# A change to a kernel

A Trainium2 kernel in raw Bass. Each change is traced through the code before it is run; then its result is given, and at the end why.

## The inputs

From the reference program:

~~~python
kernel_name = 'mk_macaron_d1_jaxref_r8_ea4a94'
~~~

The reference program's inputs, by name, type and shape:

~~~text
L0_attn_x: float32 [4, 1024, 128]
L0_attn_w_down_q: float32 [64, 128]
L0_attn_w_down_kv: float32 [64, 128]
L0_attn_w_up_q: float32 [1024, 64]
L0_attn_w_up_k: float32 [1024, 64]
L0_attn_w_up_v: float32 [1024, 64]
L0_attn_w_out: float32 [128, 1024]
L0_attn_ln_scale: float32 [128]
L0_attn_ln_bias: float32 [128]
L0_ffn_Wg: float32 [8, 128, 128]
L0_ffn_Wu: float32 [8, 128, 128]
L0_ffn_Wd: float32 [8, 128, 128]
L0_ffn_Wr: float32 [128, 8]
L0_ffn_temperature: float32 [1]
~~~

## The kernel

This version passes the check below. Parts that the changes do not touch are left out, as marked.

~~~python
from contextlib import ExitStack
import numpy as np
import concourse.bass as bass
from concourse import mybir
F32 = mybir.dt.float32
F16 = mybir.dt.float16
ALU = mybir.AluOpType
ACT = mybir.ActivationFunctionType
AX = mybir.AxisListType
B, S, D = 4, 1024, 128
H, DH = 16, 64
E, I = 8, 128
P = 128
T = B * S
NT = T // P
NQ = T // 512
TB = S // P
PAIRS = H // 2
UNITS = B * PAIRS
GROUPS = UNITS // 2
HALF = H * DH // 2
EPS = 1e-5
ZONE_LOW = float(0.5 - np.log(4.0 / 3.0))
CENTER = float(1.0 / np.e)
Z_LOW = float(np.log(ZONE_LOW / (1.0 - ZONE_LOW)))
MAX_SCALE = 64.0
def rope_tables():
    inv_freq = 1.0 / 10000.0 ** (np.arange(0, DH, 2, dtype=np.float32) / DH)
    freqs = np.outer(np.arange(S, dtype=np.float32), inv_freq)
    cos = np.concatenate([np.cos(freqs), np.cos(freqs)], -1)[:, ::2]
    sin = np.concatenate([np.sin(freqs), np.sin(freqs)], -1)[:, ::2]
    return np.stack([np.tile(cos.T[:DH // 2], (4, 1)), np.tile(sin.T[:DH // 2], (4, 1))], 1).astype(np.float32)
def up_columns(wq, wk):
    four = np.stack([np.transpose(w)[:, i::2] for w in (wq, wk) for i in range(2)], 1)
    return np.concatenate([four, four], 0)
def build(nc, x, wg, wu, wd, wr, temp, wdq, wdkv, wup_in, wuv, wo, lns, lnb, rope, out):
    with ExitStack() as ctx:
        def sb(name, shape, dt=F32):
            return ctx.enter_context(nc.sbuf_tensor(name, shape, dt))
        def sem(name):
            return ctx.enter_context(nc.semaphore(name))
        ps = ctx.enter_context(nc.psum_tensor("ps", [P, 8, 512], F32))
        xg = sb("xg", [P, B + 2, TB, D])
        xs = xg[:, 1:B + 1].rearrange("p b t d -> p (b t) d")
        ident = sb("ident", [P, P])
        ident16 = sb("ident16", [P, P], F16)
        xt_hi = sb("xt_hi", [P, T], F16)
        xt_lo = sb("xt_lo", [P, T], F16)
        w_ffn = {n: (sb(n + "_hi", [P, E, P], F16), sb(n + "_lo", [P, E, P], F16)) for n in ("wg", "wu")}
        wd32 = sb("wd32", [P, E, P])
        wd_hi, wd_lo = sb("wd_hi", [P, E, P], F16), sb("wd_lo", [P, E, P], F16)
        wr_hi, wr_lo = sb("wr_hi", [P, E], F16), sb("wr_lo", [P, E], F16)
        rtemp = sb("rtemp", [P, 1])
        rev = sb("rev", [P, E])
        GT = (B + 2) * TB
        stat6 = sb("stat6", [P, GT, 6])
        m_dif = sb("mean_dif", [P, GT])
        tanh_bias = sb("tanh_bias", [P, 2])
        rstd, nmr, rstd2, rr, nmrr, rstd_1 = (
            sb(n, [P, GT]) for n in ("rstd", "minus_mean_rstd", "rstd2", "rstd_both", "minus_mean_both", "rstd_plus_1"))
        in_sbuf = sb("chain_temporaries", [P, 8, GT])
        in_psum = ps[:, 4, 0:8 * GT].rearrange("p (c n) -> p c n", c=8)
        cq_t, ckv_t = xt_hi, xt_lo
        CV = 2 * DH + 1
        cv_all = sb("cv_all", [P, NT, CV], F16)
        wc_hi = sb("wc_hi", [P, PAIRS, D], F16)
        wc_lo = sb("wc_lo", [P, PAIRS, D], F16)
        wup = sb("wup", [P, 4, 2, HALF], F16)
        wdn = sb("w_down_twice", [P, 2, 2, DH])
        lnsb = sb("lnsb", [P, 2])
        cs = sb("cs", [P, 2, S])
        big = 30 * 1024 - 800
        area = sb("area", [P, big])
        area_at = [0]
        def carve(n, dt=F32):
            words = n if dt is F32 else n // 2
            a = area[:, area_at[0]:area_at[0] + words]
            area_at[0] += words
            assert area_at[0] <= big, area_at
            return a if dt is F32 else a.bitcast(dt)
        FFN_WORDS, RING = 9 * 1024, 4
        area_at[0] = FFN_WORDS
        st = {n: carve(E * P) for n in ("wg", "wu")}
        st_up = carve(4 * HALF).rearrange("p (w n) -> p w n", w=4)
        st_v = carve(PAIRS * DH)
        st_o = carve(PAIRS * D)
        st_r = carve(E)
        staging_end = area_at[0]
        s_x = [sem(f"x_loaded_{n}") for n in range(B)]
        s_w = [sem(n + "_loaded") for n in ("wr", "wg", "wu", "wd")]
# ... lines 91 to 101 left out
            def load_x(c):
                sp.dma_start(xs[:, 8 * c:8 * c + 8, :], x_v[:, 8 * c:8 * c + 8, :]).then_inc(s_x[c], 16)
# ... lines 104 to 113 left out
        def load_scalar(act):
            act.dma_start(rtemp[:, 0:1], temp.rearrange("(p a) -> p a", a=1).broadcast_to([P, 1])).then_inc(s_small, 16)
            for r in range(2):
                act.dma_start(wdn[:, 0, r, :], wdq).then_inc(s_small, 16)
                act.dma_start(wdn[:, 1, r, :], wdkv).then_inc(s_small, 16)
            act.dma_start(lnsb[:, 0:1], lns.rearrange("(p a) -> p a", a=1)).then_inc(s_small, 16)
            act.dma_start(lnsb[:, 1:2], lnb.rearrange("(p a) -> p a", a=1)).then_inc(s_small, 16)
            act.dma_start(st_v.rearrange("p (j r) -> p j r", j=PAIRS), wuv.rearrange("(j p) r -> p j r", p=P)).then_inc(s_small, 16)
            act.dma_start(st_o.rearrange("p (j d) -> p j d", j=PAIRS), wo.rearrange("(j p) d -> p j d", p=P)).then_inc(s_small, 16)
        def high_half(act, n):
            src, hi, _ = split[n]
            act.wait_ge(s_w[n], 16)
            nc.scalar.copy(hi, src).then_inc(s_hi, 1)
        def low_halves(pool):
            for n, (src, hi, lo) in enumerate(split):
                pool.wait_ge(s_w[n], 16)
                pool.wait_ge(s_hi, n + 1)
                nc.gpsimd.tensor_tensor(lo, src, hi, ALU.subtract).then_inc(s_lo, 1)
        def identities(pool):
            nc.gpsimd.memset(ident[:], 0.0).then_inc(s_idz, 1)
            nc.gpsimd.memset(ident16[:], 0.0).then_inc(s_idz, 1)
            pool.wait_ge(s_idz, 2)
            for m in (ident, ident16):
                nc.gpsimd.affine_select(out=m[:], in_=m[:], compare_op=ALU.not_equal, fill=1.0, base=0,
                                        pattern=[[-1, P]], channel_multiplier=1).then_inc(s_id, 1)
            pool.wait_ge(s_id, 2)
            nc.gpsimd.memset(cv_all[:, :, DH:DH + 1], 1.0).then_inc(s_c0, 1)
        def constants(v):
            nc.vector.memset(tanh_bias[:, 0:1], (0.5 - CENTER) * 0.5 / 0.1).then_inc(s_c0, 1)
            nc.vector.memset(tanh_bias[:, 1:2], (0.5 - CENTER) * 0.5 / 0.3).then_inc(s_c0, 1)
            for e in range(E):
                nc.vector.memset(rev[:, e:e + 1], float(E - e)).then_inc(s_c0, 1)
            nc.vector.memset(xg[:, 0], 0.0).then_inc(s_c0, 1)
            nc.vector.memset(xg[:, B + 1], 0.0).then_inc(s_c0, 1)
            nc.vector.memset(mm[:], 0.0).then_inc(s_mmz, 1)
        def latent_out_product(pe):
            for g in range(2):
                for hh in range(2):
                    rows = slice(64 * hh, 64 * hh + 64)
                    for j in range(4 * g, 4 * g + 4):
                        last = nc.tensor.matmul(ps[rows, 6 + g, D * (j % 4):D * (j % 4) + D], st_v[rows, DH * j:DH * j + DH],
                                                st_o[rows, D * j:D * j + D], start=True, stop=True)
                last.then_inc(s_wc, 1)
        def latent_out_high(act, g):
            act.wait_ge(s_wc, g + 1)
            nc.scalar.copy(wc_hi[:, 4 * g:4 * g + 4, :], ps[:, 6 + g, :].rearrange("p (j d) -> p j d", d=D)).then_inc(s_wch, 1)
        def latent_out_low(v, g):
            v.wait_ge(s_wch, g + 1)
            nc.vector.tensor_tensor(wc_lo[:, 4 * g:4 * g + 4, :], ps[:, 6 + g, :].rearrange("p (j d) -> p j d", d=D),
                                    wc_hi[:, 4 * g:4 * g + 4, :], ALU.subtract).then_inc(s_wcr, 1)
        def up_high(act, w):
            act.wait_ge(s_up, 16)
            nc.scalar.copy(wup[:, w, 0, :], st_up[:, w, :]).then_inc(s_uph, 1)
        def down_high(act, n):
            act.wait_ge(s_w[3], 16)
            nc.scalar.copy(wd_hi[:, 4 * n:4 * n + 4, :], wd32[:, 4 * n:4 * n + 4, :]).then_inc(s_wdh, 1)
        def down_low(pool, n):
            pool.wait_ge(s_wdh, n + 1)
            part = slice(4 * n, 4 * n + 4)
            nc.gpsimd.tensor_tensor(wd_lo[:, part, :], wd32[:, part, :], wd_hi[:, part, :], ALU.subtract).then_inc(s_wdl, 1)
        def up_low(pool, n):
            pool.wait_ge(s_uph, n + 1)
            nc.gpsimd.tensor_tensor(wup[:, n, 1, :], st_up[:, n, :], wup[:, n, 0, :], ALU.subtract).then_inc(s_upl, 1)
        def inverse_root(link, v_eps, minus_half, root, tmp, result):
            i32 = mybir.dt.int32
            link(lambda: nc.vector.tensor_scalar(root.bitcast(i32), v_eps.bitcast(i32), -0.5, float(0x5F3759DF), ALU.mult, ALU.add))
            link(lambda: nc.vector.tensor_scalar(minus_half, v_eps, -0.5, None, ALU.mult), 2)
            for n in range(3):
                link(lambda: nc.vector.tensor_tensor(tmp, minus_half, root, ALU.mult))
                link(lambda: nc.vector.tensor_tensor(tmp, tmp, root, ALU.mult))
                link(lambda n=n: nc.vector.scalar_tensor_tensor(result if n == 2 else root, tmp, 1.5, root, ALU.add, ALU.mult))
        def chain(v, s, base):
            at = [0]
            def link(make, back=1):
                done = base + (at[0] + 1 - back)
                if done > 0:
                    v.wait_ge(s, done)
                make().then_inc(s, 1)
                at[0] += 1
            return link, at
        def norm(v, g, groups, s_chain, base, s_done, home, twice=False):
            link, at = chain(v, s_chain, base)
            at_g = slice(g * TB, (g + groups) * TB)
            rt, nm, rt2, both, nmb, plus1, md = (t[:, at_g] for t in (rstd, nmr, rstd2, rr, nmrr, rstd_1, m_dif))
            ms, vs, md_, m_, var_, v_e, m_h, tm = (home[:, c, at_g] for c in range(8))
            m_e = stat6[:, at_g, 1]
            def stats(n):
                xj = xg[:, g + n // TB, n % TB, :]
                at[0] += 1
                nc.vector.bn_stats(stat6[:, g * TB + n, :], xj).then_inc(s_chain, 1)
            made = []
            def do(make, back=1):
                made.append(lambda: link(make, back))
            do(lambda: nc.vector.tensor_reduce(ms, stat6[:, at_g, 1:5:3], AX.X, ALU.add))
            do(lambda: nc.vector.tensor_reduce(vs, stat6[:, at_g, 2:6:3], AX.X, ALU.add), 2)
            do(lambda: nc.vector.scalar_tensor_tensor(md, m_e, 2.0, ms, ALU.mult, ALU.subtract), 2)
            do(lambda: nc.vector.scalar_tensor_tensor(md_, m_e, 2.0, ms, ALU.mult, ALU.subtract), 3)
            do(lambda: nc.vector.tensor_scalar(m_, ms, 0.5, None, ALU.mult), 4)
            do(lambda: nc.vector.scalar_tensor_tensor(md, md_, 0.25, md, ALU.mult, ALU.mult), 2)
            do(lambda: nc.vector.scalar_tensor_tensor(var_, vs, 1.0 / D, md, ALU.mult, ALU.add))
            do(lambda: nc.vector.tensor_scalar(v_e, var_, EPS, None, ALU.add))
            inverse_root(do, v_e, m_h, rt, tm, rt)
            if twice:
                do(lambda: nc.vector.tensor_tensor(v_e, var_, rt, ALU.mult))
                do(lambda: nc.vector.tensor_tensor(v_e, v_e, rt, ALU.mult))
                do(lambda: nc.vector.tensor_scalar(v_e, v_e, EPS, None, ALU.add))
                inverse_root(do, v_e, m_h, rt2, tm, var_)
                do(lambda: nc.vector.tensor_tensor(both, var_, rt, ALU.mult))
                do(lambda: nc.vector.scalar_tensor_tensor(nmb, m_, -1.0, both, ALU.mult, ALU.mult))
            count = TB * groups + len(made)
            def last():
                assert at[0] == count, at
                v.wait_ge(s_chain, base + count)
                if twice:
                    nc.vector.tensor_scalar(plus1, rt, 1.0, None, ALU.add)
                nc.vector.scalar_tensor_tensor(nm, m_, -1.0, rt, ALU.mult, ALU.mult).then_inc(s_done, 1)
            return [lambda n=n: stats(n) for n in range(TB * groups)] + made + [last], base + count
        area_at[0] = 0
        qk = {n: carve(4 * S, F16).rearrange("p (u h n) -> p u h n", u=2, h=2) for n in ("Q1", "K1")}
# ... lines 233 to 237 left out
        def clear(v, n):
            if n > 8:
                v.wait_ge(s_qz, 8)
                nc.vector.memset(qk["K2"][64:65, (n - 9) // 2, (n - 9) % 2, :], -MAX_SCALE).then_inc(s_qz, 1)
                return
            if n < 8:
                t_ = qk[("Q2", "K2")[n // 4]][:, (n // 2) % 2, n % 2, :]
            else:
                t_ = cx
            nc.vector.memset(t_, 0.0).then_inc(s_qz, 1)
# ... lines 248 to 262 left out
        rsum = carve(4)
        mm = sb("max_columns", [P, 2, P])
        s_mf, s_mr = sem("misc_filled"), sem("misc_read")
        s_rc, s_rh, s_rl = sem("rotated_sum"), sem("rotated_hi"), sem("rotated_lo")
# ... lines 267 to 272 left out
        def ffn(name, at):
# ... lines 274 to 284 left out
            def temporaries(p):
                bank, small = (6, ps[:, 7, 256:256 + 3 * TB]) if p == 0 and not first else (5, ps[:, 4, 8 * GT:8 * GT + 3 * TB])
                parts = ps[:, bank, :].rearrange("p (c n) -> p c n", n=TB * E)
                return (parts[:, 0:2, :], parts[:, 2:4, :], *(parts[:, c, :].rearrange("p (t e) -> p t e", e=E) for c in range(4, 8)),
                        *(small[:, TB * c:TB * c + TB] for c in range(3)))
# ... lines 290 to 302 left out
            w_out = nc.dram_tensor(name + "_w_rows_in_dram", (B, E, S), F32).ap()
# ... lines 304 to 309 left out
            def low_by_pool(i):
                return i % 16 in (6, 8, 10) and i < 16 * B - 1
            def low_ready(i):
                mine = sum(low_by_pool(n) for n in range(i + 1))
                return (s_hlp, mine) if low_by_pool(i) else (s_hl, i + 1 - mine)
            s_y = sem(name + "_y_added")
            (g_hi, g_lo), (u_hi, u_lo) = (w_ffn[n] for n in ("wg", "wu"))
            ROUTE_LINKS, WC_AT = 25, 14
# ... lines 318 to 320 left out
            def transposed(p, a):
                return 6 if first and p == 0 and a == 1 else 5 if not first and p > 0 else 7
            def turns(body):
                for t in range(B):
                    body(t, t == B - 1)
            def sync(sp):
                o_v = out.rearrange("(n p) d -> p n d", p=P)
                def weights_to_all(i, t, k):
                    if k == 0:
                        sp.wait_ge(s_wo, 16 * (t + 1))
                    if i < by_product:
                        return
                    if i >= RING:
                        sp.wait_ge(s_gw, i - (RING - 1))
                    row = w_out[t, k % E, 512 * (k // E):512 * (k // E) + 512].unsqueeze(0)
                    sp.dma_start(w_all[:, i % RING, :], row.broadcast_to([P, 512])).then_inc(s_wa[i % RING], 16)
                def rows_out(t):
                    sp.wait_ge(s_wt, t + 1)
                    sp.dma_start(w_out[t].rearrange("e (n q) -> (e n) q", q=P), w_rows[0:E * TB, t % 2, :]).then_inc(s_wo, 16)
                def write_out(n0, n1, added):
                    sp.wait_ge(s_y, added)
                    sp.dma_start(o_v[:, n0:n1, :], xs[:, n0:n1, :]).then_inc(s_out, 16)
                def turn(t, last):
                    for k in range(16):
                        weights_to_all(t * 16 + k, t, k)
                        if not last and k == (15 if first else 15):
                            rows_out(t + 1)
                        if not first and t > 0 and k == 8:
                            write_out(TB * (t - 1), TB * t, 2 * t + 1)
                def end():
                    if first:
                        sp.wait_ge(s_rope, 16)
                    else:
                        write_out(TB * (B - 1), TB * (B - 1) + 4, 2 * B)
                        write_out(TB * (B - 1) + 4, TB * B, 2 * B + 1)
                        sp.wait_ge(s_out, (B + 1) * 16)
                start = [lambda: load_sync(sp)] if first else []
                return start + [lambda: rows_out(0)], [lambda: turns(turn), end]
            def tensor(pe, early=()):
                def transpose(p, a):
                    pe.wait_ge(s_xn, 2 * p + (a + 1))
                    if a == 1 and not (first and p == 0):
                        pe.wait_ge(s_xlo, 2 * p + 1)
                    elif first and p > 0:
                        pe.wait_ge(s_y, 2 * p - 1)
                    elif p > 0:
                        pe.wait_ge(s_wt, p)
                    for j in range(4):
                        last = nc.tensor.transpose(ps[:, transposed(p, a), P * j:P * j + P], xn[:, a, j, :], ident[:])
                    last.then_inc(s_xT, 1)
                def router(p):
                    pe.wait_ge(s_xlo, 2 * p + 2)
                    if not first and p > 0:
                        pe.wait_ge(s_y, 2 * p - 1)
                    for j in range(TB):
                        cols = bass.ds(p * S + P * j, P)
                        for k, (a, b) in enumerate(((xt_hi, wr_hi), (xt_hi, wr_lo), (xt_lo, wr_hi))):
                            last = nc.tensor.matmul(ps[:, 7, E * j:E * j + E], a[:, cols], b[:],
                                                    start=(j == 0 and k == 0), stop=(k == 2), skip_group_check=True)
                    last.then_inc(s_z, 1)
                def weight_rows(p):
                    pe.wait_ge(s_routed, p + 1)
                    if first and p > 0:
                        pe.wait_ge(s_y, 2 * p)
                    nc.tensor.transpose(ps[0:E * TB, 6 if first or p == 0 else 5, 0:P], w_by_expert.rearrange("p e t -> p (e t)"), ident[:]).then_inc(s_wr, 1)
                def row_on_all(k):
                    if k == 0:
                        pe.wait_ge(s_wt, 1)
                    for j in range(4):
                        one = ident[0:E * TB, TB * k + j:TB * k + j + 1].broadcast_to([E * TB, P])
                        last = nc.tensor.matmul(ps[:, row_bank[k], P * j:P * j + P], one, w_rows[0:E * TB, 0, :],
                                                start=(j == 0), stop=True, skip_group_check=True)
                    last.then_inc(s_row, 1)
                def gate_up(i, t, k):
                    e, b = k % E, k % 2
                    cols = bass.ds(t * S + 512 * (k // E), 512)
                    for w_h, w_l, bank, read, done in ((g_hi, g_lo, 0, s_si, s_g), (u_hi, u_lo, 2, s_hw, s_u)):
                        if not (t == 0 and k < 2):
                            pe.wait_ge(read, i - 1)
                        o = ps[:, bank + b, :]
                        nc.tensor.matmul(o, w_h[:, e, :], xt_hi[:, cols], start=True, stop=False)
                        nc.tensor.matmul(o, w_h[:, e, :], xt_lo[:, cols], start=False, stop=False)
                        nc.tensor.matmul(o, w_l[:, e, :], xt_hi[:, cols], start=False, stop=True).then_inc(done, 1)
                def down(i, t, k, last_turn):
                    e, b = k % E, k % 2
# ... lines 406 to 417 left out
                    for j in range(4):
                        o, tokens = ps[:, 6 + k // E, P * j:P * j + P], slice(P * j, P * j + P)
                        if first:
                            last = nc.tensor.matmul(o, hw[:, b, tokens], wd32[:, e, :], start=(e == 0 and j == 0), stop=(e == E - 1),
                                                    skip_group_check=True)
                        else:
                            nc.tensor.matmul(o, hw_hi[:, i % 3, tokens], wd_hi[:, e, :], start=(e == 0 and j == 0), stop=False,
                                             skip_group_check=True)
                            nc.tensor.matmul(o, hw_hi[:, i % 3, tokens], wd_lo[:, e, :], start=False, stop=False, skip_group_check=True)
                            last = nc.tensor.matmul(o, hw_lo[:, i % 3, tokens], wd_hi[:, e, :], start=False, stop=(e == E - 1),
                                                    skip_group_check=True)
                    last.then_inc(s_dn, 1)
                def turn(t, last):
# ... lines 431 to 454 left out
                    if last and not first:
                        down(t * 16 + 14, t, 14, True)
                        down(t * 16 + 15, t, 15, True)
                if first:
                    def weights_ready(n):
                        pe.wait_ge(s_lo, n)
                    def product():
                        pe.wait_ge(s_small, 144)
                        pe.wait_ge(s_xlo, 2)
                        pe.wait_ge(s_zr, 1)
                        latent_out_product(pe)
                    def banks_ready():
                        pe.wait_ge(s_wcr, 2)
                        pe.wait_ge(s_w[3], 16)
# ... lines 469 to 477 left out
                def normed(p, a):
                    act.wait_ge(s_rstd, min(p + 1, 3) if first else 1 + p // 3)
                    if p > 0:
                        act.wait_ge(s_xT, 2 * p + (a - 1))
                    for j in range(4):
                        n = 4 * a + j
                        xj = xg[:, bass.ds(p + 1, 1), n, :].rearrange("p b d -> p (b d)")
                        at_n = bass.ds((p + 1) * TB + n, 1)
                        last = nc.scalar.activation(xn[:, a, j, :], xj, ACT.Identity, scale=rstd[:, at_n], bias=nmr[:, at_n])
                    last.then_inc(s_xn, 1)
                def hi(p, a):
                    act.wait_ge(s_xT, 2 * p + (a + 1))
                    nc.scalar.copy(xt_hi[:, bass.ds(p * S + 512 * a, 512)], ps[:, transposed(p, a), :]).then_inc(s_xhi, 1)
                def tanh_z(p):
                    act.wait_ge(s_zr, p + 1)
                    nc.scalar.activation(th, z, ACT.Tanh, scale=0.5).then_inc(s_th, 1)
                def tanh_dist(p):
                    act.wait_ge(s_th, p + 1)
                    th_ = th.rearrange("p t e -> p (t e)")
                    for m, width in enumerate((0.1, 0.3)):
                        nc.scalar.activation(t01[:, m], th_, ACT.Tanh, scale=0.5 * 0.5 / width,
                                             bias=tanh_bias[:, m:m + 1]).then_inc(s_tt, 1)
                    act.wait_ge(s_tt, 2 * p + 2)
                    nc.scalar.activation(temporaries(p)[0], t01, ACT.Abs, scale=0.5).then_inc(s_ex, 1)
                def rows(p):
                    act.wait_ge(s_wr, p + 1)
                    nc.scalar.copy(w_rows[0:E * TB, p % 2, :], ps[0:E * TB, 6 if first or p == 0 else 5, 0:P]).then_inc(s_wt, 1)
                def silu(i, t, k):
                    act.wait_ge(s_g, i + 1)
                    if i >= 2:
                        act.wait_ge(s_gw, i - 1)
                    nc.scalar.activation(gate[:, k % 2, :], ps[:, k % 2, :], ACT.Silu).then_inc(s_si, 1)
# ... lines 510 to 537 left out
                def half_normed():
                    act.wait_ge(s_xn, 1)
                    act.wait_ge(s_xnd, 1)
                    act.sem_inc(s_xn, 1)
                def tanhs():
                    tanh_z(0)
                    tanh_dist(0)
# ... lines 545 to 578 left out
            def vector(v):
                def lo(p, a):
                    v.wait_ge(s_xhi, 2 * p + (a + 1))
                    cols = bass.ds(p * S + 512 * a, 512)
                    nc.vector.tensor_tensor(xt_lo[:, cols], ps[:, transposed(p, a), :], xt_hi[:, cols], ALU.subtract).then_inc(s_xlo, 1)
                def logits(p):
                    v.wait_ge(s_z, p + 1)
                    nc.vector.tensor_scalar(z, ps[:, 7, 0:TB * E].rearrange("p (t e) -> p t e", e=E), rtemp[:, 0:1],
                                            None, ALU.mult).then_inc(s_zr, 1)
                def wide(t):
                    return t.unsqueeze(2).broadcast_to([P, TB, E])
                def flat(t):
                    return t.rearrange("p t e -> p (t e)")
# ... lines 592 to 599 left out
                    def do(make, back=1):
                        parts.append(lambda: link(make, back))
# ... lines 602 to 628 left out
                    def normalized():
                        assert at[0] == ROUTE_LINKS, at
                        v.wait_ge(s_rc, p * ROUTE_LINKS + ROUTE_LINKS)
                        tt(w_by_expert.rearrange("p e t -> p t e"), w, wide(r7), ALU.mult).then_inc(s_routed, 1)
                    return parts + [normalized]
                def add_y(t, a):
                    v.wait_ge(s_dn, t * 16 + (10 if a == 0 else 2))
                    xq = xg[:, bass.ds(t + (1 - a), 1), 4 * a:4 * a + 4, :].rearrange("p b t d -> p (b t) d")
                    y_ = ps[:, 6 + a, :].rearrange("p (t d) -> p t d", d=D)
                    nc.vector.scalar_tensor_tensor(xq, y_, 0.5, xq, ALU.mult, ALU.add).then_inc(s_y, 1)
                norm_at = [0]
                def low_half(i):
                    v.wait_ge(s_hh, i + 1)
                    if i > 0:
                        v.wait_ge(s_dn, i)
                    nc.vector.tensor_tensor(hw_lo[:, i % 3, :], hw[:, i % 2, :], hw_hi[:, i % 3, :], ALU.subtract).then_inc(s_hl, 1)
                def weighted_here(k):
                    v.wait_ge(s_si, k + 1)
                    v.wait_ge(s_row, k + 1)
                    nc.vector.tensor_tensor(gw[:, k, :], gate[:, k, :], ps[:, row_bank[k], :], ALU.mult).then_inc(s_gw, 1)
                def turn(t, last):
# ... lines 650 to 652 left out
                    if not last:
# ... lines 654 to 657 left out
                        if t == 0:
                            jobs.append((norm(v, *((3, 2) if first else (4, 1)), s_ch, norm_at[0], s_rstd, in_psum)[0],
                                         {0: 4, 2: 4, 3: 4, 4: 4, 5: 4, 11: 5, 12: 5, 13: 5, 14: 5}))
                        for parts, n_after in jobs:
# ... lines 662 to 666 left out
                    if first and t >= 2:
                        parts, an_at[0] = norm(v, *((1, 2) if t == 2 else (3, 1)), s_an, an_at[0], s_ann, in_psum, True)
                        parts[0] = lambda stats=parts[0]: (v.wait_ge(s_y, 2 * t + 1), stats())
                        for k in range(1, 16):
# ... lines 671 to 699 left out
                def rest():
                    turns(turn)
                    if not first:
                        low_half(16 * B - 1)
                    add_y(B, 1)
                if not first:
                    parts, norm_at[0] = norm(v, 1, 3, s_ch, 0, s_rstd, ps[:, 6, 0:8 * GT].rearrange("p (c n) -> p c n", c=8))
                    return parts + [lambda: lo(0, 0), lambda: lo(0, 1), lambda: logits(0)] + route(0), [rest]
                def normed_here():
                    v.wait_ge(s_rstd, 1)
                    for n in range(4, TB):
                        at_n = slice(TB + n, TB + n + 1)
                        last = nc.vector.tensor_scalar(xn[:, 1, n - 4, :], xg[:, 1, n, :], rstd[:, at_n], nmr[:, at_n], ALU.mult, ALU.add)
                    last.then_inc(s_xnd, 1)
                def start():
                    constants(v)
                    v.wait_ge(s_x[0], 16)
                    parts, at_ = norm(v, 1, 1, s_ch, 0, s_rstd, in_psum)
                    for f in parts:
                        f()
# ... lines 720 to 727 left out
                    v.wait_ge(s_c0, 13)
                    norm_parts, norm_at[0] = norm(v, 2, 1, s_ch, at_, s_rstd, in_psum)
                    route_parts = route(0)
                    for f in norm_parts[:TB]:
                        f()
                    for n, f in enumerate(route_parts):
# ... lines 734 to 736 left out
                    latent_out_low(v, 1)
                    for f in norm_parts[TB:]:
                        f()
                    for c in (2, 3):
                        v.wait_ge(s_x[c], 16)
                return [start], [rest]
            return (sync, tensor, scalar, gpsimd, vector), (s_si, s_hw, s_y)
        s_out = sem("out_written")
        s_an, s_ann = sem("attention_norm_chain"), sem("attention_norms")
        an_at = [0]
        (first_sync, first_tensor, first_scalar, first_gpsimd, first_vector), (s_si1, s_hw1, s_y1) = ffn("f1", 0)
        s_yr, s_yn, s_yT = sem("y_residual"), sem("yn_done"), sem("yT_done")
        s_h32 = sem("h32_done")
        s_lat, s_lhi, s_llo = sem("latents_product"), sem("latents_hi"), sem("latents_lo")
        spare = p_lo.rearrange("p s n -> p (s n)").bitcast(F32)
        yn = spare[:, 0:1024].rearrange("p (s j d) -> p s j d", s=2, j=4)
        h32 = spare[:, 1024:2048].rearrange("p (s n) -> p s n", s=2)
        SUMS, CASTS, LOWS = {1: (6, 1), 7: (7, 0), 9: (7, 1), 15: (8, 0)}, {2: 6, 10: 7}, {3: (6, 0), 5: (6, 1), 11: (7, 0), 13: (7, 1)}
        CHUNKS = 4 * GROUPS
        STEPS = 16
        def tiles(kind, off, hd, *span):
            return [(kind, off, hd, i) for i in range(*span)]
        letters = {"a": tiles("A", 0, 1, 10, 16), "b": tiles("A", 1, 0, 16), "c": tiles("A", 1, 1, 10),
                   "r": [("R", n, 0, i) for n in (7, 8) for i in range(2)],
                   "T": tiles("OT", -1, 0, 2), "P": tiles("OP", -1, 0, 2), "m": tiles("M", 0, 1, 1), "n": tiles("M", 1, 0, 1)}
        of_letter = {c: list(tiles_) for c, tiles_ in letters.items()}
        pe_order = ("axapayq apxaqay xTpqym pTxqryb xybpq rpbxqy bxPbpyqbP xpbybq bxbybpq bxbypbq bxcybpq pxncqcy rxcypq pcrxyq cxcpqy xcpcqcy").split()
        dve_order = ("aaaL aSCaa TtLm Ttrb bL rbS bPbLbPC bb bbb LbbSb bCcbL ncc rc LcrS cc LCccc").split()
        plan = {s: [letters[c].pop(0) for c in step if c not in "xypq"] for s, step in enumerate(pe_order)}
        assert not any(letters.values())
        letters = {"r": [("R", n, 0, i) for n in range(7) for i in range(2)], "a": tiles("A", 0, 0, 16), "m": tiles("M", 0, 0, 1),
                   "b": tiles("A", 0, 1, 10)}
        pe_start = "trrlrrrrtrtrltrrrlrtlataaablaaaaaaaabtalralababmbbbrbSbb"
        dve_start = "lrrlrrrrNNrrrrNrlNlraaalabaaaaaaaablalraababmbbblrbbb"
        act_start = "nfnnhfhncxfcfnchfxxcnhfnxhnxxhfxcxfhhc"
        pool_start = "ssoossssooossooossssoooos"
        before = [letters[c].pop(0) for c in pe_start if c in letters]
        assert not any(letters.values())
        read_before = {item: n + 1 for n, item in enumerate(before)}
        after = [("OT", -1, 0, 0), ("OT", -1, 0, 1), ("OP", -1, 0, 0), ("OP", -1, 0, 1)]
        def items(s, left):
            u = UNITS - 1 - left
            return [i for i in plan[s] if (2 * u + i[1] < CHUNKS if i[0] == "R" else i[1] <= left)]
        def read_by(item, left):
            return [i for s in range(STEPS) for i in items(s, left)].index(item) + 1
        def buffer_of(c):
            return ((c // 4) % 2, 2)[(c // 2) % 2], slice(512 * (c % 2), 512 * (c % 2) + 512)
        def rotation_read(c):
            if c < 7:
                return read_before[("R", c, 0, 1)]
            u = (c - 7) // 2
            n = len(before) + sum(len(items(s, UNITS - 1 - v)) for v in range(u) for s in range(STEPS))
            return n + read_by(("R", c - 2 * u, 0, 1), UNITS - 1 - u)
        def run_units(prologue, unit):
            prologue()
            n = len(before)
            for u in range(UNITS):
                left = UNITS - 1 - u
                unit(u, u % 2, left, n, n % 2)
                n += sum(len(items(s, left)) for s in range(STEPS))
            return n
        (sync, tensor, scalar, gpsimd, vector), _ = ffn("f2", ra_at)
        LATE_PE, LATE_ACT = {7: 2, 8: 1, 14: 1}, {6: 2, 7: 1, 8: 1, 9: 1, 14: 1}
        EARLY_DVE = {s: 1 for s in range(4, 16)}
        LATE_DVE = {1: 4, 2: 14, 3: 2, 6: 1, 8: 1, 9: 4, 10: 6, 11: 4, 12: 2, 13: 4, 14: 7}
        with nc.Block() as block:
            @block.tensor
            def _(pe):
                late, second = tensor(pe)
                def misc(item, u, k, n, par, ot_read=None):
# ... lines 807 to 811 left out
                    if kind == "R":
# ... lines 813 to 818 left out
                        src = (cq_t, ckv_t)[kind_][:, t0:t0 + 512]
                        nc.tensor.matmul(bank, wup[:, which, 0, j0:j0 + P], src, start=True, stop=False)
                        last = nc.tensor.matmul(bank, wup[:, which, 1, j0:j0 + P], src, start=False, stop=True)
                    elif kind == "A":
                        if i == 0:
# ... lines 824 to 826 left out
                        last = nc.tensor.matmul(bank, qk["Q1"][:, slot, hd, P * qt:P * qt + P],
                                                qk["K1"][:, slot, hd, 512 * kh:512 * kh + 512], start=True, stop=True)
                    elif kind == "M":
                        pe.wait_ge(s_mm, w * 2 + (hd + 1))
# ... lines 831 to 835 left out
                    else:
                        pe.wait_ge(s_oh, u * 2 + (i + 1))
                        pe.wait_ge(s_mr, ot_read[i])
                        for t in range(4):
                            a = [c_[:, 4 * i + t, :] for c_ in (cxt_hi, cxt_lo)]
                            for m, (x_, y_) in enumerate(((0, 0), (0, 1), (1, 0))):
                                last = nc.tensor.matmul(bank[:, P * t:P * t + P], a[x_], (wc_hi, wc_lo)[y_][:, w % PAIRS, :],
                                                        start=(t == 0 and m == 0), stop=(m == 2), skip_group_check=True)
                    last.then_inc(s_mf, 1)
                def scores(u, k, s, kk):
                    hd, qh, kt = s // 8, (s // 4) % 2, 2 * (s % 4) + kk
                    if s % 8 == 0 and kk == 0:
                        pe.wait_ge(s_mrow, (u * 2 + (hd + 2)) * 16)
                    o = ps[:, 2 * (s % 2) + kk, :]
                    keys, qs = slice(P * kt, P * kt + P), slice(512 * qh, 512 * qh + 512)
                    nc.tensor.matmul(o, qk["K1"][:, k, hd, keys], qk["Q1"][:, k, hd, qs], start=True, stop=False)
                    return nc.tensor.matmul(o, qk["K2"][:, k, hd, keys], qk["Q2"][:, k, hd, qs], start=False, stop=True)
                def pv(u, k, s, kk):
                    kt = 2 * (s % 4) + kk
                    g = u * STEPS + s
                    latents = cv_all[:, (u // PAIRS) * TB + kt, :]
                    if kk == 0:
                        if s % 4 == 0:
                            pe.wait_ge(s_cx, u * 4 + (s // 4 + 1))
                        if g % 2 == 1:
                            pe.wait_ge(s_pd, (g + 1) // 2)
                        pe.wait_ge(s_pp, g + 1)
                    for j in range(4):
                        c = 512 * kk + P * j
                        o = ps[:, 4 + (s // 4) % 2, (DH + 1) * j:(DH + 1) * (j + 1)]
                        first = kt == 0 and j == 0
                        nc.tensor.matmul(o, p_hi[:, s % 4, c:c + P], latents[:, 0:DH + 1], start=first, stop=False,
                                         skip_group_check=True)
                        nc.tensor.matmul(o[:, 0:DH], p_hi[:, s % 4, c:c + P], latents[:, DH + 1:CV], start=False,
                                         stop=False, skip_group_check=True)
                        last = nc.tensor.matmul(o, p_lo[:, s % 4, c:c + P], latents[:, 0:DH + 1], start=False,
                                                stop=(kt == 7), skip_group_check=True)
                    return last
                def transposes(q):
                    pe.wait_ge(s_yn, q + 1)
                    if q >= 1:
                        pe.wait_ge(s_h32, q)
                    for j in range(4):
                        last = nc.tensor.transpose(ps[:, 0, P * j:P * j + P], yn[:, q % 2, j, :], ident[:])
                    last.then_inc(s_yT, 1)
                def latents(q):
                    pe.wait_ge(s_h32, q + 1)
                    if q >= 2:
                        pe.wait_ge(s_llo, 3 * (q - 1))
                    for k in range(2):
                        nc.tensor.matmul(ps[:, 2 + 2 * k + q % 2, :], wdn[:, k].rearrange("p r n -> p (r n)"), h32[:, q % 2, :],
                                         start=True, stop=True).then_inc(s_lat, 1)
                    if q >= 1:
                        pe.wait_ge(s_llo, 3 * q)
                    for j in range(4):
                        last = nc.tensor.matmul(ps[:, 1, DH * j:DH * j + DH], h32[:, q % 2, P * j:P * j + P], wdn[:, 1, 0, :],
                                                start=(j == 0), stop=True, skip_group_check=True)
                    last.then_inc(s_lat, 1)
                def transposes_early():
                    pe.wait_ge(s_si1, 16 * B - 1)
                    transposes(0)
                def latents_early():
                    pe.wait_ge(s_hw1, 16 * B - 1)
                    pe.wait_ge(s_si1, 16 * B)
                    pe.wait_ge(s_ann, 2)
                    latents(0)
                for part in sum(first_tensor(pe, (transposes_early, latents_early)), []):
                    part()
                def prologue():
                    todo, qt, ql = list(before), 1, 1
                    pe.wait_ge(s_y1, 2 * B + 1)
                    pe.wait_ge(s_uph, 4)
                    pe.wait_ge(s_upl, 4)
                    for c in pe_start:
                        if c == "t":
                            transposes(qt)
                            qt += 1
                        elif c == "l":
                            latents(ql)
# ... lines 915 to 931 left out
                            def first_half(t=t, v_=v_, k_=k_, g=g):
                                pe.wait_ge(s_e16, g + 1)
                                pe.wait_ge(s_e32, g + 1)
                                scores(v_, k_, t, t % 2)
                            def second_half(t=t, v_=v_, k_=k_, g=g):
                                if t % 2:
                                    pe.wait_ge(s_pd, (g + 1) // 2)
                                scores(v_, k_, t, 1 - t % 2).then_inc(s_s, 1)
# ... lines 940 to 969 left out
            def _(v):
# ... lines 971 to 973 left out
                def misc(item, u, k, n, par):
# ... lines 975 to 996 left out
                    elif kind == "OT":
                        c_ = slice(4 * i, 4 * i + 4)
                        nc.vector.tensor_copy(cxt_hi[:, c_, :], bank.rearrange("p (t n) -> p t n", t=4)).then_inc(s_oh, 1)
                    else:
                        grp = (u + (off + PAIRS)) // PAIRS
                        xo = xg[:, bass.ds(grp, 1), 4 * i:4 * i + 4, :].rearrange("p b t d -> p (b t) d")
                        nc.vector.tensor_tensor(xo, xo, bank.rearrange("p (t d) -> p t d", d=D), ALU.add).then_inc(s_mr, 1)
                def context_low(item, u, par):
                    i = item[3]
                    c_ = slice(4 * i, 4 * i + 4)
                    v.wait_ge(s_oh, u * 2 + (i + 1))
                    nc.vector.tensor_tensor(cxt_lo[:, c_, :], ps[:, 6 + par, :].rearrange("p (t n) -> p t n", t=4), cxt_hi[:, c_, :],
                                            ALU.subtract).then_inc(s_mr, 1)
                def low(g, s):
                    v.wait_ge(s_ea, (g + 1) // 2)
                    v.wait_ge(s_e16, g + 1)
                    nc.vector.tensor_tensor(p_lo[:, s % 4, 0:512], ps[:, 2, :], p_hi[:, s % 4, 0:512],
                                            ALU.subtract).then_inc(s_pd, 1)
                def latents_low(q):
                    cols = slice(512 * q, 512 * q + 512)
                    for k, dst in enumerate((cq_t, ckv_t)):
                        v.wait_ge(s_lhi, 3 * q + k + 1)
                        nc.vector.tensor_tensor(dst[64:128, cols], ps[64:128, 2 + 2 * k + q % 2, :], dst[64:128, cols],
                                                ALU.subtract).then_inc(s_llo, 1)
                    v.wait_ge(s_lhi, 3 * q + 3)
                    cvt = cv_all[:, 4 * q:4 * q + 4, :]
                    both = ps[:, 1, 0:256].rearrange("p (t r) -> p t r", r=DH)
                    nc.vector.tensor_tensor(cvt[:, :, DH + 1:CV], both, cvt[:, :, 0:DH], ALU.subtract).then_inc(s_llo, 1)
                def prologue():
                    v.sem_inc(s_cx, 2)
                    v.wait_ge(s_y1, 2 * B + 1)
                    v.wait_ge(s_rope, 16)
                    norm_parts = norm(v, B, 1, s_an, an_at[0], s_ann, in_sbuf, True)[0]
                    todo, ql = list(before), 0
                    for c in dve_start:
                        if c == "N":
                            for part in norm_parts[:11]:
                                part()
                            del norm_parts[:11]
                        elif c == "l":
                            latents_low(ql)
                            ql += 1
                        else:
                            n = len(before) - len(todo)
                            misc(todo.pop(0), 0, 0, n, n % 2)
                    assert not todo and ql == NQ and not norm_parts
                def row_sums(u, grp):
                    o = ps[:, 4 + grp % 2, 0:4 * (DH + 1)].rearrange("p (t r) -> p t r", r=DH + 1)
                    v.wait_ge(s_pv, u * STEPS + (4 * grp + 4))
                    v.wait_ge(s_cx, u * 4 + (grp + 2))
                    nc.vector.reciprocal(rsum, o[:, :, DH]).then_inc(s_rs, 1)
                def context(u, grp):
                    hd, qh = grp // 2, grp % 2
                    o = ps[:, 4 + grp % 2, 0:4 * (DH + 1)].rearrange("p (t r) -> p t r", r=DH + 1)
                    v.wait_ge(s_rs, u * 4 + (grp + 1))
                    nc.vector.tensor_tensor(cx[:, 4 * qh:4 * qh + 4, DH * hd:DH * hd + DH], o[:, :, 0:DH],
                                            rsum.unsqueeze(2).broadcast_to([P, 4, DH]), ALU.mult).then_inc(s_cx, 1)
                def unit(u, k, left, n, par):
                    for s in range(STEPS):
                        todo = items(s, left)
                        grp = (u, s // 4 - 1) if s > 3 else (u - 1, 3)
                        for c in dve_order[s]:
# ... lines 1059 to 1092 left out
            def _(act):
# ... lines 1094 to 1096 left out
                def exps(g, s):
                    act.wait_ge(s_s, g + 1)
                    if g > 3:
                        act.wait_ge(s_pv, g - 3)
                    sc = ps[:, 2 * (s % 2):2 * (s % 2) + 2, :].rearrange("p b n -> p (b n)")
                    nc.scalar.activation(p_hi[:, s % 4, :], sc, ACT.Exp, scale=0.125).then_inc(s_e16, 1)
                    if s % 2 == 0:
                        nc.scalar.activation(p32_even[:, (s // 2) % 2, :], sc, ACT.Exp, scale=0.125).then_inc(s_e32, 1)
                    else:
                        nc.scalar.activation(p32_odd[:, (s // 2) % 2, :], ps[:, 3, :], ACT.Exp, scale=0.125).then_inc(s_e32, 1)
                        act.wait_ge(s_e16, g + 1)
                        nc.scalar.activation(ps[:, 2, :], ps[:, 2, :], ACT.Exp, scale=0.125).then_inc(s_ea, 1)
                def rot_hi(c):
                    act.wait_ge(s_rc, 2 * (c + 1))
                    group, kind = c // 4, (c // 2) % 2
                    if kind == 0 and group >= 2:
                        for done in s_sq[0] + s_sq[1]:
                            act.wait_ge(done, (group - 1) * 48)
                    if kind == 1 and group >= 1:
                        for done in s_sk[0] + s_sk[1]:
                            act.wait_ge(done, group * 48)
                    b_, h_ = buffer_of(c)
                    nc.scalar.copy(r_hi[:, b_, :, h_], rc[:, c % 2]).then_inc(s_rh, 1)
                def normed(q):
                    if q >= 2:
                        act.wait_ge(s_yT, q - 1)
                    if q % 2 == 0 and q != 2:
                        act.wait_ge(s_ann, max(1, q // 2))
                    for j in range(4):
                        n = 4 * q + j
                        last = nc.scalar.activation(yn[:, q % 2, j, :], xs[:, n, :], ACT.Identity,
                                                    scale=rr[:, TB + n:TB + n + 1], bias=nmrr[:, TB + n:TB + n + 1])
                    last.then_inc(s_yn, 1)
                def residual(q):
                    act.wait_ge(s_yn, q + 1)
                    for n in range(4 * q, 4 * q + 4):
                        nc.scalar.activation(xs[:, n, :], xs[:, n, :], ACT.Identity, scale=rstd_1[:, TB + n:TB + n + 1],
                                             bias=nmr[:, TB + n:TB + n + 1]).then_inc(s_yr, 1)
                def affine(q):
                    act.wait_ge(s_yT, q + 1)
                    if q >= 2:
                        act.wait_ge(s_lat, 3 * (q - 1))
                    nc.scalar.activation(h32[:, q % 2, :], ps[:, 0, :], ACT.Identity, scale=lnsb[:, 0:1],
                                         bias=lnsb[:, 1:2]).then_inc(s_h32, 1)
                def latents_high(q):
                    cols = slice(512 * q, 512 * q + 512)
                    for k, dst in enumerate((cq_t, ckv_t)):
                        act.wait_ge(s_lat, 3 * q + k + 1)
                        nc.scalar.copy(dst[:, cols], ps[:, 2 + 2 * k + q % 2, :]).then_inc(s_lhi, 1)
                    act.wait_ge(s_lat, 3 * q + 3)
                    both = ps[:, 1, 0:256].rearrange("p (t r) -> p t r", r=DH)
                    nc.scalar.copy(cv_all[:, 4 * q:4 * q + 4, 0:DH], both).then_inc(s_lhi, 1)
                def prologue():
                    act.wait_ge(s_small, 144)
                    done = dict.fromkeys("nxfhc", 0)
                    for c in act_start:
                        {"n": normed, "x": residual, "f": affine, "h": latents_high, "c": rot_hi}[c](done[c])
                        done[c] += 1
                    assert [done[c] for c in "nxfhc"] == [NQ, NQ, NQ, NQ, 6]
                    exps(0, 0)
                def unit(u, k, left, n, par):
                    for s in range(STEPS):
                        if s + 1 < STEPS or left >= 1:
                            exps(u * STEPS + (s + 1), (s + 1) % STEPS)
                        if s in CASTS and 2 * u + CASTS[s] < CHUNKS:
                            rot_hi(2 * u + CASTS[s])
                        if left == 0:
                            for _ in range(LATE_ACT.get(s, 0)):
                                late.pop(0)()
# ... lines 1166 to 1173 left out
                def low(g, s):
                    pool.wait_ge(s_e32, g + 1)
                    pool.wait_ge(s_e16, g + 1)
                    c0, src = (512, p32_odd) if s % 2 else (0, p32_even)
                    nc.gpsimd.tensor_tensor(p_lo[:, s % 4, c0:], src[:, (s // 2) % 2, :], p_hi[:, s % 4, c0:],
                                            ALU.subtract).then_inc(s_pp, 1)
                def rot_sum(c, i):
                    pool.wait_ge(s_mr, rotation_read(c))
                    if c >= 2:
                        pool.wait_ge(s_rl, 2 * (c - 1))
                    nc.gpsimd.tensor_tensor(rc[:, c % 2, i, :], ra[:, c % 2, i, :], rb[:, c % 2, i, :],
                                            (ALU.subtract, ALU.add)[i]).then_inc(s_rc, 1)
                def rot_lo(c, i):
                    pool.wait_ge(s_rh, c + 1)
                    b_, h_ = buffer_of(c)
                    nc.gpsimd.tensor_tensor(r_lo[:, b_, i, h_], rc[:, c % 2, i, :], r_hi[:, b_, i, h_],
                                            ALU.subtract).then_inc(s_rl, 1)
                def prologue():
                    done = dict.fromkeys("so", 0)
                    for c in pool_start:
                        {"s": rot_sum, "o": rot_lo}[c](done[c] // 2, done[c] % 2)
                        done[c] += 1
                    assert [done[c] for c in "so"] == [13, 12]
                def unit(u, k, left, n, par):
                    for s in range(STEPS):
                        low(u * STEPS + s, s)
                        for table, work in ((SUMS, rot_sum), (LOWS, rot_lo)):
                            if s in table and 2 * u + table[s][0] < CHUNKS:
                                work(2 * u + table[s][0], table[s][1])
# ... lines 1203 to 1210 left out
                def stack(w, slot, hd, kind):
                    group, head = w // 2, 2 * (w % 2) + hd
                    sp.wait_ge(s_rh, 4 * group + 2 * kind + 2)
                    sp.wait_ge(s_rl, 2 * (4 * group + 2 * kind + 2))
                    b_ = buffer_of(4 * group + 2 * kind)[0]
                    hi, lo = (t[32 * head:32 * head + 32, b_].rearrange("p c n -> p (c n)") for t in (r_hi, r_lo))
                    if kind == 0:
                        moves = (("Q1", 0, hi), ("Q1", 64, lo), ("Q2", 0, hi))
                    else:
                        moves = (("K1", 0, hi), ("K1", 64, hi), ("K2", 0, lo))
                    for name_, row, src in moves:
                        sp.dma_start(qk[name_][row:row + 64, slot, hd, :], src).then_inc((s_sq, s_sk)[kind][slot][hd], 16)
                def max_row(slot, hd, read):
                    sp.wait_ge(s_mr, read)
                    sp.dma_start(qk["Q2"][64:65, slot, hd, :], mt[0:8, hd, :]).then_inc(s_mrow, 16)
                def prologue():
                    sp.sem_inc(s_mrow, 16)
                    for w in range(2):
                        for kind in range(2):
                            for hd in range(2):
                                stack(w, w, hd, kind)
                    max_row(0, 0, read_before[("M", 0, 0, 0)])
# ... lines 1233 to 1250 left out
_INS = ["x", "wg", "wu", "wd", "wr", "temp", "wdq", "wdkv", "wup", "wuv", "wo", "lns", "lnb", "rope"]
def kernel(L0_attn_x, L0_attn_w_down_q, L0_attn_w_down_kv, L0_attn_w_up_q, L0_attn_w_up_k, L0_attn_w_up_v, L0_attn_w_out,
# ... lines 1253 to 1263 left out
    for n in _INS:
        a = np.ascontiguousarray(given[n])
        arrays["in_" + n] = a
        args.append(nc.dram_tensor("in_" + n, a.shape, mybir.dt.from_np(a.dtype), kind="ExternalInput").ap())
    args.append(nc.dram_tensor("out_x", (T, D), F32, kind="ExternalOutput").ap())
# ... lines 1269 to 1272 left out
~~~

## The check

Each version is built for the chip and then run in the instruction-level simulator with its race detector on. The run must end, and the outputs must be finite and agree with the reference within bounds. A version can fail by a data race, a semaphore race, a deadlock, NaN or inf, wrong values, a read of memory that it has not written, or a refusal by the build. The simulator fills memory that was never written with NaN and refuses most reads of bytes that still belong to an earlier tile. The race detector takes semaphore waits and drains, with what follows from them, as order. Queue order serves between TensorE's matmuls and transposes, except in the row-tile case below; on another engine it does not order a compute instruction's write after an earlier compute instruction's read, whatever the distance. It also counts as data races, when nothing orders them, two engines on one PSUM bank and 32-partition quadrant, reads included; two matmuls from different row tiles of one tiling mode into one bank and quadrant; and two Pool instructions in which different Q7 cores both read or both write the same 16 partitions, the cores being counted from each operand's start partition. A wait on an engine's compute instruction covers its earlier compute instructions. Most reads of SBUF or PSUM bytes last written under another tensor's name are refused, padding included.

## Change 1, to the kernel above

~~~diff
--- before.py
+++ after.py
@@ -58,7 +58,6 @@
         tanh_bias = sb("tanh_bias", [P, 2])
         rstd, nmr, rstd2, rr, nmrr, rstd_1 = (
             sb(n, [P, GT]) for n in ("rstd", "minus_mean_rstd", "rstd2", "rstd_both", "minus_mean_both", "rstd_plus_1"))
-        in_sbuf = sb("chain_temporaries", [P, 8, GT])
         in_psum = ps[:, 4, 0:8 * GT].rearrange("p (c n) -> p c n", c=8)
         cq_t, ckv_t = xt_hi, xt_lo
         CV = 2 * DH + 1
@@ -195,7 +194,8 @@
             link, at = chain(v, s_chain, base)
             at_g = slice(g * TB, (g + groups) * TB)
             rt, nm, rt2, both, nmb, plus1, md = (t[:, at_g] for t in (rstd, nmr, rstd2, rr, nmrr, rstd_1, m_dif))
-            ms, vs, md_, m_, var_, v_e, m_h, tm = (home[:, c, at_g] for c in range(8))
+            at_h = at_g if home.shape[2] == GT else slice(0, TB * groups)
+            ms, vs, md_, m_, var_, v_e, m_h, tm = (home[:, c, at_h] for c in range(8))
             m_e = stat6[:, at_g, 1]
             def stats(n):
                 xj = xg[:, g + n // TB, n % TB, :]
@@ -1026,7 +1026,7 @@
                     v.sem_inc(s_cx, 2)
                     v.wait_ge(s_y1, 2 * B + 1)
                     v.wait_ge(s_rope, 16)
-                    norm_parts = norm(v, B, 1, s_an, an_at[0], s_ann, in_sbuf, True)[0]
+                    norm_parts = norm(v, B, 1, s_an, an_at[0], s_ann, ps[:, 1, 256:512].rearrange("p (c n) -> p c n", c=8), True)[0]
                     todo, ql = list(before), 0
                     for c in dve_start:
                         if c == "N":
~~~

### Trace

1. Hunks, in order.
 - Hunk 1 removes the SBUF tensor `chain_temporaries`, [P, 8, 48], and the name `in_sbuf`.
 - Hunk 2 adds `at_h` in `norm`. It indexes the eight temporaries with `at_g` if `home.shape[2] == GT`, else with 0 to TB*groups.
 - Hunk 3 gives the group-B norm of the attention prologue, on Vector, a home in PSUM bank 1, columns 256 to 511, seen as [P, 8, 32].

2. Do the shapes fit? GT = (4+2)*8 = 48. The old PSUM homes are 8*48 = 384 columns, shape[2] = 48, so `at_g` stays in use there. The new home has 256 columns, shape[2] = 32, groups = 1, so `at_h` = 0:8, inside 32. Column 256 starts past `ps[:, 1, 0:256]`, which the latents use, so no bytes overlap.

3. Does the name `in_sbuf` survive? Every printed `norm` call other than the changed one uses `in_psum` or a bank 6 slice. No printed use remains. SBUF only shrinks.

4. Are the operands legal? The Trainium skill's PSUM page says a Vector instruction may take at most one tensor input from PSUM. `md_` reads `m_e` (SBUF) and `ms`; `var_` reads `vs` and `md` (SBUF); `minus_half` times `root` pairs PSUM with `rt` or `rt2` in SBUF; `both` reads `var_` and `rt`; `nm` and `nmb` read `m_` with an SBUF tensor. Each has one PSUM input. All are 4-byte accesses. Each temporary is written in the chain before its first read, with `link` waits between.

5. Who else touches bank 1 at this time? On TensorE, `latents(q)` writes `ps[:, 1, DH * j:DH * j + DH]` on all quadrants. On ScalarE, `latents_high(q)` reads `ps[:, 1, 0:256]`. Disjoint columns do not help: the Trainium skill's PSUM page states a collision for any two engines in one bank and quadrant. Order must come from semaphores.

6. Where do the norm parts run? The list has 8 stats, 8 links, 11 for the first root, 3, 11 for the second, 2, and `last`: 44, four N of 11. In `dve_start` "lrrlrrrrNNrrrrNrlNlr...", the first N is 8 stats (SBUF only), then `ms`, `vs` and the first `md`, so bank 1 is touched from part 9 on. NN follows `latents_low(1)` and six R reads. The third N follows ten R reads, and the fourth follows `latents_low(2)`.

7. Is TensorE held off during NN? `latents(2)` is the second "l" of `pe_start` "trrlrrrrtrtrl". Its waits are `s_h32` >= 3, then `s_llo` >= 3*(2-1) = 3, and `s_llo` >= 6 before the bank 1 matmuls. `latents_low(0)` and `latents_low(1)` supply six, both before NN. Its R items, eight before it, have their bank-reuse waits in omitted lines; with alternating banks, item 7 would need the read of item 5, also before NN.

8. Could `s_h32` bring order? `affine(2)` needs `s_yT` >= 3 and `s_lat` >= 3; `transposes(2)` needs `s_yn` >= 3. `normed(2)` skips `s_ann` because of `q != 2`. The new norm's increment of `s_ann` comes only in part 44, and none of these waits asks for it. Nothing printed ties NN to `latents(2)`.

9. The fourth N gives a second case. `latents(3)` waits `s_llo` >= 9, met by `latents_low(2)`, directly before that N. Eleven R items precede it on TensorE, and eleven reads precede that N on Vector, so a reuse wait again needs at most earlier reads. Its four matmuls into bank 1 are unordered with the final links and `last`.

10. The ScalarE side: `latents_high(2)` waits `s_lat` >= 9 and reads bank 1. Vector's third N precedes `latents_low(2)`, and nothing in `latents_high(2)` waits for that N. A read against Vector's accesses in the same bank is a conflict too.

11. Do values suffer apart from that? A `start=True` at j == 0 clears bits, not data, so the temporaries would survive a properly ordered run. No added cycle of waits appears, and `s_an` counts are unchanged.

12. Weighing: shapes, operands and counts close. Bank 1 is shared by Vector's norm chain with TensorE's `latents(2)` and `latents(3)` and ScalarE's casts, without a semaphore path in the printed lines. The omitted R waits are the only remaining source of order, and they would have to wait on reads later than bank reuse needs. The forecast is a PSUM bank conflict in the attention prologue.

Verdict before the run: it fails with a data race (chance of passing: 5 in 100).

### Result

The version failed with a data race.

~~~text
PsumBankConflict: PSUM bank conflict (core 0): DVE WRITE(ps) and the earlier PE WRITE(ps) both use PSUM bank 1, partitions 0-31, and nothing orders them: the earlier instruction is PE instruction #846 and engine DVE is only synchronized with PE instructions through #828.
Prior Instruction I-1163 :  PE Matmult out=[dt.float32@ps_set+704:[[4096, 128], [1, 64]]] in=[dt.float32@w_down_twice_set+128:[[256, 128], [1, 64]], dt.float32@area_set+10624:[[29920, 128], [1, 128]]] start_tensor_calc=False stop_tensor_calc=True tile_size=(128, 128) tile_position=(0, 0)  update:S[latents_product]++1
Current Instruction I-24440 : DVE TensorReduce wait:S[attention_norm_chain]>=102 out=[dt.float32@ps_set+768:[[4096, 128], [1, 8]]] in=[dt.float32@stat6_set+193:[[288, 128], [6, 8], [3, 2]]] op=AluOpType.add axis=AxisListType.X  update:S[attention_norm_chain]++1
~~~

## Trying a fix

Steps 7 and 8 found it. The DVE write is the first link: `s_an` >= 102 is 94 earlier links plus 8 stats, column 768 is bank 1, column 256. PE #846, likely in `latents(2)`, lies beyond #828. Step 9's later links need the same cure.

~~~diff
--- before.py
+++ after.py
@@ -888,4 +888,6 @@
                     if q >= 1:
                         pe.wait_ge(s_llo, 3 * q)
+                    if q >= 2:
+                        pe.wait_ge(s_ann, 3)
                     for j in range(4):
                         last = nc.tensor.matmul(ps[:, 1, DH * j:DH * j + DH], h32[:, q % 2, P * j:P * j + P], wdn[:, 1, 0, :],
@@ -1031,7 +1033,7 @@
                     for c in dve_start:
                         if c == "N":
-                            for part in norm_parts[:11]:
+                            for part in norm_parts:
                                 part()
-                            del norm_parts[:11]
+                            del norm_parts[:]
                         elif c == "l":
                             latents_low(ql)
~~~

All 44 parts now run at the first N, after `latents_low(1)` has waited for `s_lhi` >= 6, so earlier bank 1 users are done. `latents(2)` then waits for the third `s_ann`, and ScalarE follows through `s_lat`. The new risk is a deadlock, but the six R reads before that N need only items that TensorE issues before `latents(2)`. The remaining N letters find an empty list. Left-out reuse waits are the remaining doubt. Chance of passing: 88 in 100.

The patched version passed the check.

The run confirms that the order now suffices and that no deadlock appears; the patched version was not run on a chip. The patch cures the fault and keeps the PSUM home. It gives up the spread of the chain between R reads: the three later N letters in `dve_start` are idle and could go. Of the "94 earlier links", 24 are stats. The wait and the move were not tested apart.

## Why change 1 failed

The deciding rule is in the check and on the PSUM page of the Trainium skill: two engines in one bank and quadrant must be ordered, disjoint columns included. A chip is exposed too: an overlap raises `PSUM_COLLISION` and can drop Vector's writes. Before the change `in_sbuf` kept this chain's temporaries out of PSUM, so no order against bank 1's users was needed.

The trace in hindsight. Steps 5 to 8 decided it: shared bank 1, first touch at part 9, and `latents(2)` held by `s_llo` values already supplied. Step 7 rested on left-out bank-reuse waits of the R items; the message settles that doubt, since the TensorE write came before Vector's write in the run and nothing orders the two. The conflicts of steps 9 and 10, with `latents(3)` and with `latents_high(2)`, were not shown by a run of their own. The patched version orders both: the chain has ended before `latents(2)` enters bank 1, and they come after that.

To carry over. When temporaries move from SBUF into spare columns of a PSUM bank, list every other engine that uses that bank in the same 32-partition quadrants. Find an order by semaphore waits or drains on both sides, after that engine's last earlier use and before its next one, read or write.
